# A change to a kernel

A Trainium2 kernel in raw Bass. Each change is traced through the code before it is run; then its result is given, and at the end why.

## The inputs

From the reference program:

~~~python
kernel_name = 'mk_flamingo_gated_d2_seqx_r8_c8ef26'
~~~

The reference program's inputs, by name, type and shape:

~~~text
x: float32 [64, 64, 128]
ctx_2048: float32 [64, 64, 256]
mask_BxS2_if0: int32 [64, 64]
g_xattn: float32 [2]
g_ffn: float32 [2]
L0_xattn_w_qkv: float32 [384, 128]
L0_xattn_w_proj: float32 [128, 128]
L0_xattn_b_proj: float32 [128]
L0_ffn_gate_w: float32 [128, 8]
L0_ffn_sh_gate: float32 [128, 256]
L0_ffn_sh_up: float32 [128, 256]
L0_ffn_sh_down: float32 [256, 128]
L0_ffn_rt_gate: float32 [8, 128, 256]
L0_ffn_rt_up: float32 [8, 128, 256]
L0_ffn_rt_down: float32 [8, 256, 128]
L1_xattn_W_in: float32 [128, 128]
L1_xattn_b_in: float32 [128]
L1_xattn_g_res: float32 [128]
L1_xattn_g_init: float32 [256]
L1_ffn_router_w: float32 [8, 128]
L1_ffn_router_b: float32 [8]
L1_ffn_expert_w: float32 [8, 128, 128]
L1_ffn_expert_b: float32 [8, 128]
~~~

## The kernel

This version passes the check below. Parts that the changes do not touch are left out, as marked.

~~~python
from contextlib import ExitStack
import numpy as np
import concourse.bass as bass
from concourse import mybir
F32 = mybir.dt.float32
F16 = mybir.dt.float16
BF16 = mybir.dt.bfloat16
I32 = mybir.dt.int32
U32 = mybir.dt.uint32
ALU = mybir.AluOpType
ACT = mybir.ActivationFunctionType
AX = mybir.AxisListType
ds = bass.ds
P = 128
CREDIT = 2
TURN = 4
EPS = 1e-5
class Tile:
    def __init__(self, n, turn=None, unroll=TURN):
        self.n, self.turn = n, turn
        self.t = n if turn is None else n + unroll * turn
        self.pair = n // 2 if turn is None else n // 2 + unroll // 2 * turn
        self.quad = n // 4 if turn is None else n // 4 + turn
        self.par, self.slot = n % 2, n % 4
    def cols(self, width):
        return ds(self.t * width, width)
    def done(self, per_tile=1, event=0):
        return (self.t + CREDIT) * per_tile + event + 1
    def freed(self, per_tile=1, event=0, back=None):
        back = CREDIT * per_tile if back is None else back
        return (self.t + CREDIT) * per_tile + event + 1 - back
    def quad_done(self, per_quad=1, event=0):
        return (self.quad + 1) * per_quad + event + 1
    def quad_freed(self, per_quad=1, event=0):
        return self.quad * per_quad + event + 1
def walk(eng, tiles, depth, step, before_loop=None, unroll=TURN):
    first = -(-depth // unroll) * unroll
    assert tiles % unroll == 0 and tiles > first
    def peeled(s):
        step(lambda lag: Tile(s - lag) if 0 <= s - lag < tiles else None)
    for s in range(first):
        peeled(s)
    if before_loop:
        before_loop()
    with eng.Fori(0, (tiles - first) // unroll) as turn:
        for k in range(unroll):
            step(lambda lag: Tile(first + k - lag, turn, unroll))
    for s in range(tiles, tiles + depth):
        peeled(s)
def walk_flat(tiles, depth, step):
    for s in range(tiles + depth):
        step(lambda lag: Tile(s - lag) if 0 <= s - lag < tiles else None)
def flamingo_gated_two_layers(nc, x, ctx_k, ctx_v_swapped, consts, gates, w_qkv, w_proj, b_proj, gate_w,
                              sh_gate_up, sh_down, rt_gate_up, rt_down, patch_mask, w_in, b_in, g_res, g_init,
                              router_w, router_b, expert_w, expert_b, out):
    NT = x.shape[1] // P
    D = P
    H, HD = 16, 8
    HG, G = 4, 4
    SEQ = 64
    E = 8
    FF = 256
    PAIRS = P // SEQ
    NS = (NT * P + E * (P - 1)) // P
    NS += -NS % TURN
    CT = 4
    NC = NT // CT
    LAGS = 6
    REGION = NT * P + P
    SPARE = NS - NT
    DW = D + 1
    AHEAD = 12
    with ExitStack() as ctx:
        def sb(name, shape, dt=F32):
            return ctx.enter_context(nc.sbuf_tensor(name, shape, dt))
        def sem(name):
            return ctx.enter_context(nc.semaphore(name))
        X = sb("X", [P, NT * D])
        CK = sb("CK", [P, NT * D])
        CV = sb("CV", [P, NT * D])
        VALL = sb("VALL", [P, NT * DW])
        CW = [P, P, P, P, E, E, NS, 1, SEQ, TURN * E, HG]
        CO = [sum(CW[:i]) for i in range(len(CW))]
        cst = sb("cst", [P, sum(CW)])
        identf, upper, ones, decay, exp_no, exp_no8, tile_start, patch_no, place_no, regions, in_group = (
            cst[:, o:o + w] for o, w in zip(CO, CW))
        ident16 = sb("ident16", [P, P], F16)
        halfneg = sb("halfneg", [P, 1])
        epsc = sb("epsc", [P, 1])
        gate = sb("gate", [P, 4])
        tgate = sb("tgate", [P, 4])
        wqkv = sb("wqkv", [P, 3 * D])
        wproj = sb("wproj", [P, D])
        bproj = sb("bproj", [P, D])
        st = sb("st", [P, 2, 6])
        mv = sb("mv", [P, 2, 2])
# ... lines 97 to 111 left out
        on = sb("on", [P, 2, D])
        onT = sb("onT", [P, 2, P])
        spare = stack.rearrange("p s w h c -> p (s w h c)").bitcast(F32)
        def twin(k):
            return spare[:, k * 2 * D:(k + 1) * 2 * D].rearrange("p (s d) -> p s d", s=2)
        XN2 = VALL.rearrange("p (t d) -> p t d", d=DW)
        XNT = sb("XNT", [P, NT * P])
        gatew = sb("gatew", [P, 64])
# ... lines 120 to 127 left out
        before = sb("before", [P, TURN, E], BF16)
# ... lines 129 to 133 left out
        places = sb("places", [P, NT], U32)
# ... lines 135 to 153 left out
        YS = sb("YS", [P, 4, D])
# ... lines 155 to 171 left out
        vv, nm, roots, shifts = (sb(n, [P, 2, 2]) for n in ("vv", "nm", "roots", "shifts"))
# ... lines 173 to 187 left out
        DP = CV
# ... lines 189 to 195 left out
        ROWS = E * REGION + SPARE * P
        sorted_x = nc.dram_tensor("sorted_x", (ROWS, DW), F32).ap()
        sorted_y = nc.dram_tensor("sorted_y", (NS * P, D), F32).ap()
        plugs = nc.dram_tensor("plugs", (NT * PAIRS, SEQ), F32).ap()
        PS = ctx.enter_context(nc.psum_tensor("PS", [P, 8, 512], F32))
        def hi_twice(par, w):
            at = stack[:, par, w, :, 0:16 if w == 0 else 32].rearrange("p h (c d) -> p h c d", c=2)
            return at[:, :, :, 0:8]
        def twice_over(src):
            return src.unsqueeze(2).to_broadcast([P, H, 2, HD])
        def bank16(b):
            return PS[:, b, :].bitcast(F16)
        TILE_CHUNKS = [(0, 2), (2, 8), (8, NT)]
# ... lines 209 to 215 left out
        gates_ready = sem("gates_ready")
        names = ("stats moments normed var_eps rstd_ready bias_added hi_ready v_kept lo_ready "
                 "ctx_hi v_half ctx_stacked xnT_done qkv_done xnT_kept qk_turned ctx_turned q_kept q_spread "
                 "k_kept ctx_kept scored maxed max_turned max_kept scored_t exped v_spread averaged "
                 "o_kept o_turned recip_ready o_normed on_turned on_kept projected x_updated")
        S = {n: sem("a_" + n) for n in names.split()}
        shift_placed = [sem("a_shift_placed0"), sem("a_shift_placed1")]
        for n in "stats moments var_eps copied normed kept xnT_done xnT_kept routed".split():
            S["r_" + n] = sem("r_" + n)
        more_in = sem("more_in")
        mask_in = sem("mask_in")
        ends_here = sem("ends_here")
        ends_step = sem("ends_step")
        late_in = sem("late_in")
        late_ready = sem("late_ready")
        shd_ready = sem("shd_ready")
        bias_ready = sem("bias_ready")
        for n in "choice faded summed ranked placed score".split():
            S["k_" + n] = sem("k_" + n)
        rank_consts = sem("rank_consts")
        all_counted = sem("all_counted")
        sort_step = sem("sort_step")
        tails_known = sem("tails_known")
        places_known = sem("places_known")
        rows_known = sem("rows_known")
        texp_ready = sem("texp_ready")
        spare_zero = sem("spare_zero")
        tails_zero = sem("tails_zero")
        scattered = sem("scattered")
        for n in "gated lifted acted down added".split():
            S["h_" + n] = sem("h_" + n)
        xs_in = [sem(f"xs_in{c}") for c in range(4)]
        for n in "turned turned_kept lifted gated acted act_turned act_kept down kept".split():
            S["e_" + n] = sem("e_" + n)
        stored = [sem(f"stored{c}") for c in range(4)]
        y_in = [sem(f"y_in{c}") for c in range(NT // 4)]
        squared = sem("squared")
        sq_summed = sem("sq_summed")
        swap_in = sem("swap_in")
        crms_step = sem("crms_step")
        plug_step = sem("plug_step")
        plug_out = sem("plug_out")
        plug_in = sem("plug_in")
        for n in "hp_ready depooled dp_kept picked placed put".split():
            S["c_" + n] = sem("c_" + n)
        for n in ("x2 stats moments vars roots means shifts hn_ready hnT_done hnT_kept added mixed x3 stats2 moments2 "
                  "normed xnT_done xnT_kept routed choice spread mask_turned mask_kept masked "
                  "summed out_ready").split():
            S["l_" + n] = sem("l_" + n)
        out_done = sem("out_done")
        block = ctx.enter_context(nc.Block())
        def arrived(eng, sems, tile):
            if tile is not None and tile.turn is None:
                for c, (lo, _) in enumerate(TILE_CHUNKS):
                    if tile.n == lo:
                        eng.wait_ge(sems[c], 16)
                        eng.nop(nofuse=True)
        def quad_credit(eng, *entries):
            for name, per_quad in entries:
                eng.sem_inc(S[name], per_quad)
        def credit(eng, *entries):
            for name, per_tile in entries:
                eng.sem_inc(S[name], CREDIT * per_tile)
        @block.sync
        def _(sp):
            sp.dma_start(X[:, 0:2 * D], x[:, 0:2 * D]).then_inc(x_in[0], 16)
            sp.dma_start(cst[:], consts).then_inc(consts_in, 16)
            sp.dma_start(CK[:, 0:2 * D], ctx_k[:, 0:2 * D]).then_inc(ck_in[0], 16)
            sp.dma_start(wqkv[:], w_qkv).then_inc(weights_in, 16)
            sp.dma_start(gate[:], gates).then_inc(consts_in, 16)
# ... lines 286 to 297 left out
            def step(stage):
                a = stage(3)
                if a:
                    sp.wait_ge(S["max_kept"], a.done())
                    for hg in range(HG):
                        sp.dma_start(qbd[32 * hg + 24:32 * hg + 25, a.slot, :, hg, :],
                                     mT[HG * hg:HG * hg + G, a.par, :]).then_inc(shift_placed[a.par], 16)
# ... lines 305 to 313 left out
            def load_and_store(stage):
                l, d = stage(0), stage(7)
                if l:
                    if not (l.turn is None and l.n < 4):
                        sp.wait_ge(S["e_acted"], l.freed(back=4))
                    row = sp.value_load(rows_of[0:1, ds(l.t, 1)], min_val=0, max_val=ROWS - P)
                    sp.dma_start(xs[:, l.slot, :], sorted_x[ds(row, P)]).then_inc(xs_in[l.slot], 16)
                if d:
                    sp.wait_ge(S["e_kept"], d.done())
                    sp.dma_start(sorted_y[ds(d.t * P, P)], YS[:, d.slot, :]).then_inc(stored[d.slot], 16)
            walk(sp, NS, 7, load_and_store)
            def store_out(stage):
                o = stage(12)
                if o:
                    sp.wait_ge(S["l_out_ready"], o.done())
                    sp.dma_start(out[:, o.cols(D)], X[:, o.cols(D)]).then_inc(out_done, 16)
            walk(sp, NT, 12, store_out)
            sp.wait_ge(out_done, 16 * NT)
        @block.gpsimd
        def _(pool):
            credit(pool, ("rstd_ready", 1), ("var_eps", 1), ("bias_added", 1), ("v_spread", 1),
                   ("v_half", 1), ("r_copied", 1), ("r_var_eps", 1),
                   ("r_kept", 1))
            quad_credit(pool, ("k_score", 2), ("k_summed", 4))
            credit(pool, *((n, 1) for n in "l_x2 l_vars l_roots l_means l_shifts l_added".split()))
            pool.memset(halfneg[:], -0.5)
            pool.memset(epsc[:], EPS)
            pool.memset(two_eps[:, 0:1], EPS * EPS / (1 + EPS))
            pool.memset(two_eps[:, 1:2], EPS)
            pool.memset(minus[:], -1.0)
            pool.memset(halves[:], -0.5)
            pool.memset(stack[:], 0.0)
            pool.memset(vp[:], 1.0).then_inc(pool_consts, 1)
            pool.wait_ge(pool_consts, 1)
            pool.memset(stack[:, :, 1:3, :, 24:25], 1.0)
            pool.memset(zeros[:], 0.0).then_inc(pool_consts, 1)
            pool.wait_ge(pool_consts, 2)
            late_loads = ((shd, sh_down), (rdn, rt_down), (w1, expert_w), (winT, w_in), (gres, g_res),
                          (rw1, router_w), (rb1, router_b), (b1, expert_b),
                          *((ginit4[:, q * D:q * D + D], g_init) for q in range(CT)),
                          *((binB4[:, q * D:q * D + D], b_in) for q in range(CT)), (rgu, rt_gate_up))
            def step(stage):
                l, f, a, m, c, b, k, e, o = (stage(i) for i in (0, 1, 4, 7, 9, 12, 13, 14, 16))
                if m:
                    pool.wait_ge(S["r_moments"], m.done())
                    pool.tensor_tensor(ve2[:, m.par:m.par + 1], mv2[:, m.par, 1:2], epsc[:], ALU.add)\
                        .then_inc(S["r_var_eps"], 1)
                    pool.tensor_copy(mvr[:, ds(m.t, 1)], mv2[:, m.par, 0:1])
                    pool.wait_ge(S["r_var_eps"], m.done())
                    pool.tensor_tensor(rstdr[:, ds(m.t, 1)], ve2[:, m.par:m.par + 1], halfneg[:], ALU.pow)\
                        .then_inc(S["r_copied"], 1)
                if a:
# ... lines 366 to 370 left out
                    for half in range(2):
# ... lines 372 to 376 left out
                        pool.tensor_copy(vp[rows, a.par, half, :, 0:HD],
                                         XN2[rows, a.t, 0:D].rearrange("p (h d) -> p h d", h=H))
                        pool.tensor_copy(vp[rows, a.par, 1 - half, :, 0:HD],
                                         CV[rows, a.cols(D)].rearrange("p (h d) -> p h d", h=H))\
                            .then_inc(S["v_spread" if half else "v_half"], 1)
                    pool.wait_ge(S["v_spread"], a.done())
                if l:
                    pool.wait_ge(S["moments"], l.done())
                    pool.tensor_tensor(ve[:, l.par:l.par + 1], mv[:, l.par, 1:2], epsc[:], ALU.add)\
                        .then_inc(S["var_eps"], 1)
# ... lines 387 to 389 left out
                if f:
                    pool.wait_ge(S["normed"], f.done())
                    if f.turn is None and f.n == 0:
                        pool.wait_ge(weights_ready, 3)
                    xt = X[:, f.cols(D)]
                    pool.tensor_tensor(xt, xt, bproj[:], ALU.add).then_inc(S["bias_added"], 1)
                if c:
                    pool.wait_ge(S["r_normed"], c.done())
                    pool.tensor_copy(XN2[:, c.t, 0:D], xr[:, c.par, :]).then_inc(S["r_kept"], 1)
                if k and k.slot == 3:
                    pool.wait_ge(S["k_faded"], k.quad_done())
                    pool.tensor_scalar(den[:], faded[:], 1.0, None, ALU.add).then_inc(S["k_score"], 1)
                    pool.wait_ge(S["k_score"], k.quad_done(2, 0))
                    pool.tensor_tensor(XN2[:, 4 * k.quad:4 * k.quad + 4, D], den[:], minus[:, 0:1].to_broadcast([P, TURN]),
                                       ALU.pow).then_inc(S["k_score"], 1)
                if b and b.slot == 3:
                    if b.quad == 0:
                        pool.wait_ge(rank_consts, 1)
                    pool.wait_ge(S["k_choice"], b.quad_done(5, 4))
# ... lines 409 to 418 left out
                if o:
                    pool.wait_ge(S["k_placed"], o.quad_done(2, 1))
                    pool.wait_ge(S["k_score"], o.quad_done(2, 1))
                    pool.wait_ge(S["r_kept"], o.done())
                    pool.indirect_dma_start(out=sorted_x,
                                            out_offset=bass.IndirectOffsetOnAxis(ap=posu[:, o.t:o.t + 1], axis=0),
                                            in_=XN2[:, o.t, :], in_offset=None).then_inc(scattered, 16)
                if l and 2 <= l.n < 12:
                    for dst, src in late_loads[2 * l.n - 4:2 * l.n - 2]:
# ... lines 428 to 431 left out
            walk_flat(NT, 16, step)
            pool.wait_ge(late_in, 16 * 17)
            for w, k in ((rdn, 2), (ginit4, 1), (binB4, 1), (w1, 3)):
                pool.tensor_scalar(w[:], w[:], tgate[:, k:k + 1], None, ALU.mult).then_inc(late_ready, 1)
            pool.wait_ge(plug_step, 2)
            pool.dma_start(plugs, pm[:, 3, :]).then_inc(plug_out, 16)
            pool.wait_ge(plug_out, 16)
            pool.wait_ge(S["h_down"], Tile(NC - 1).done())
            for q in range(PAIRS):
                rows = slice(SEQ * q, SEQ * q + SEQ)
                pool.dma_start(plug[rows].rearrange("p (t s) -> p t s", t=NT),
                               plugs.rearrange("(t q) s -> q t s", q=PAIRS)[q:q + 1].to_broadcast([SEQ, NT, SEQ]))\
                    .then_inc(plug_in, 16)
            pool.wait_ge(sq_summed, 2 * NC + 2)
            for q in range(PAIRS):
                pool.dma_start(ssv[SEQ * q:SEQ * q + SEQ, 1, :], ssv[SEQ * (1 - q):SEQ * (2 - q), 0, :])\
                    .then_inc(swap_in, 16)
            pool.wait_ge(swap_in, 32)
            pool.tensor_tensor(crms[:], ssk[:], ssv[:, 1, :], ALU.add).then_inc(crms_step, 1)
            pool.wait_ge(crms_step, 1)
            pool.tensor_scalar(crms[:], crms[:], 0.5 / D, EPS, ALU.mult, ALU.add).then_inc(crms_step, 1)
            pool.wait_ge(crms_step, 2)
            pool.tensor_tensor(crms[:], crms[:], halfneg[:].to_broadcast([P, NT]), ALU.pow).then_inc(crms_step, 1)
            def gather(t):
                pool.indirect_dma_start(out=XN2[:, t, 0:D], out_offset=None, in_=sorted_y,
                                        in_offset=bass.IndirectOffsetOnAxis(ap=places[:, t:t + 1], axis=0))\
                    .then_inc(y_in[t // 4], 16)
            pool.wait_ge(places_known, 1)
            for done in stored:
                pool.wait_ge(done, 16 * (NS // 4))
            for t in range(AHEAD):
                gather(t)
            def last_step(stage):
                x, v, f, a = (stage(i) for i in (0, 2, 4, 6))
                if x:
                    if x.t + AHEAD < NT:
                        gather(x.t + AHEAD)
                    if x.slot == 0:
                        pool.wait_ge(y_in[x.quad], 64)
                    pool.tensor_tensor(X[:, x.cols(D)], X[:, x.cols(D)], XN2[:, x.t, 0:D], ALU.add)\
                        .then_inc(S["l_x2"], 1)
                if v or a:
                    turn = v.done() if v else a.done() + 4
                    both = slice(0 if v else 1, 2 if a else 1)
                    par = (v or a).par
                    if v:
                        pool.wait_ge(S["l_moments"], v.done())
                        pool.wait_ge(S["l_hn_ready"], v.freed())
                    if a:
                        pool.wait_ge(S["l_moments2"], a.done())
                        pool.wait_ge(S["l_normed"], a.freed())
                    pool.tensor_tensor(vv[:, par, both], mm[:, par, both, 1], two_eps[:, both], ALU.add)\
                        .then_inc(S["l_vars"], 1)
                    pool.tensor_tensor(nm[:, par, both], mm[:, par, both, 0], minus[:, both], ALU.mult)\
                        .then_inc(S["l_means"], 1)
                    pool.wait_ge(S["l_vars"], turn)
                    pool.tensor_tensor(roots[:, par, both], vv[:, par, both], halves[:, both], ALU.pow)\
                        .then_inc(S["l_roots"], 1)
                    pool.wait_ge(S["l_means"], turn)
                    pool.wait_ge(S["l_roots"], turn)
                    pool.tensor_tensor(shifts[:, par, both], nm[:, par, both], roots[:, par, both], ALU.mult)\
                        .then_inc(S["l_shifts"], 1)
                if f:
                    pool.wait_ge(S["l_hn_ready"], f.done())
                    if f.turn is None and f.n == 0:
                        pool.wait_ge(S["c_put"], Tile(NC - 1).done())
                    pool.tensor_tensor(X[:, f.cols(D)], X[:, f.cols(D)], DP[:, f.cols(D)], ALU.add)\
                        .then_inc(S["l_added"], 1)
            walk_flat(NT, 12, last_step)
        @block.scalar
        def _(act):
            credit(act, ("xnT_kept", 1), ("exped", 4), ("on_kept", 1), ("hi_ready", 1), ("v_kept", 1),
                   ("max_kept", 1), ("o_kept", 1), ("ctx_hi", 1), ("q_kept", 1), ("ctx_kept", 1),
                   ("r_xnT_kept", 1))
# ... lines 506 to 508 left out
            def ctx_hi(f):
                arrived(act, ck_in, f)
                act.wait_ge(S["ctx_turned"], f.freed())
                nc.scalar.copy(hi_twice(f.par, 2), twice_over(CK[:, f.cols(D)].rearrange("p (h d) -> p h d", h=H)))\
                    .then_inc(S["ctx_hi"], 1)
            def exp_chunk(b, j):
                act.wait_ge(S["scored_t"], b.done(4, j))
                act.wait_ge(S["averaged"], b.freed(4, j, back=4))
                nc.scalar.activation(pexp[:, j, :], PS[:, 2 + j % 2, :], ACT.Exp).then_inc(S["exped"], 1)
            def step(stage):
# ... lines 519 to 547 left out
                if f:
# ... lines 549 to 553 left out
                    last.then_inc(S["hi_ready"], 1)
                    nc.scalar.copy(XN2[:, ds(f.t, 1), 0:D], PS[:, 4, 3 * P:4 * P].unsqueeze(1)).then_inc(S["v_kept"], 1)
                if b:
                    exp_chunk(b, 2)
                if c:
                    act.wait_ge(S["r_routed"], c.freed())
                    act.wait_ge(S["r_xnT_done"], c.done())
                    nc.scalar.copy(xrT[:, c.par, :], PS[:, 6, 2 * P:3 * P])
                    nc.scalar.copy(XNT[:, c.cols(P)], PS[:, 6, 2 * P:3 * P]).then_inc(S["r_xnT_kept"], 1)
                if b:
                    exp_chunk(b, 3)
# ... lines 565 to 579 left out
            def shared_step(stage):
                c = stage(0)
                if c:
                    for i in range(2):
                        act.wait_ge(S["h_lifted"], c.done(2, i))
                        act.wait_ge(S["h_acted"], c.freed(2, i, back=2))
                        nc.scalar.activation(sg[:, i, :], PS[:, 2 * i, :], ACT.Silu).then_inc(S["h_gated"], 1)
# ... lines 587 to 608 left out
            walk(act, NS, 7, sorted_step)
            act.wait_ge(S["e_kept"], Tile(NS - 1).done())
            for c in range(NC):
                l = Tile(c)
                if c == 0:
                    act.wait_ge(crms_step, 3)
                    act.wait_ge(S["e_acted"], Tile(NS - 1).done())
                act.wait_ge(S["c_depooled"], l.freed())
                for q in range(CT):
# ... lines 618 to 621 left out
            def last_step(stage):
                l, f, n, b, m = (stage(i) for i in (3, 4, 7, 8, 10))
                if l:
                    act.wait_ge(S["l_hnT_done"], l.freed())
                    act.wait_ge(S["l_shifts"], l.done())
                    nc.scalar.activation(hn[:, l.par, :], X[:, l.cols(D)], ACT.Identity,
                                         bias=shifts[:, l.par, 0:1], scale=roots[:, l.par, 0:1]).then_inc(S["l_hn_ready"], 1)
                if n:
                    act.wait_ge(S["l_xnT_done"], n.freed())
                    act.wait_ge(S["l_shifts"], n.done() + 4)
                    nc.scalar.activation(xn[:, n.par, :], X[:, n.cols(D)], ACT.Identity, bias=shifts[:, n.par, 1:2],
                                         scale=roots[:, n.par, 1:2]).then_inc(S["l_normed"], 1)
                if f:
                    act.wait_ge(S["l_mixed"], f.freed())
                    act.wait_ge(S["l_hnT_done"], f.done())
                    nc.scalar.copy(hnT[:, f.par, :], PS[:, 0, 0:P]).then_inc(S["l_hnT_kept"], 1)
                if b:
                    if not (b.turn is None and b.n < 2):
                        act.wait_ge(S["l_masked"], b.freed(back=4))
                    act.wait_ge(S["l_xnT_done"], b.done())
                    nc.scalar.copy(xnT4[:, b.slot, :], PS[:, 2, 0:P]).then_inc(S["l_xnT_kept"], 1)
                if m:
                    act.wait_ge(S["l_summed"], m.freed())
                    act.wait_ge(S["l_mask_turned"], m.done())
                    nc.scalar.copy(mask1T[:, m.par, :], bank16(0)[0:E, 512:512 + P]).then_inc(S["l_mask_kept"], 1)
            walk(act, NT, 12, last_step)
        @block.vector
        def _(dve):
# ... lines 650 to 675 left out
            def rank_constants():
                dve.tensor_copy(upper16[:], upper)
                dve.tensor_copy(ones16[:], ones)
                dve.memset(before[:, 0, :], 0.0)
                dve.tensor_scalar(edges[:], exp_no, float(REGION), float(REGION), ALU.mult, ALU.add)
                dve.tensor_copy(regions16[:], regions).then_inc(rank_consts, 1)
# ... lines 682 to 696 left out
            def place(k):
                dve.wait_ge(S["k_ranked"], k.quad_done())
                dve.tensor_tensor(mine[:], ranks, onehot[:], ALU.mult).then_inc(S["k_placed"], 1)
                dve.wait_ge(S["k_placed"], k.quad_done(2, 0))
                dve.tensor_reduce(posu[:, ds(k.quad * TURN, TURN)], mine[:], AX.X, ALU.max).then_inc(S["k_placed"], 1)
            def max_chunk(a, j):
                dve.wait_ge(S["scored"], a.done(4, j))
                dve.tensor_reduce(negm[:, a.par, :, j], PS[:, j % 2, :].rearrange("p (h k) -> p h k", h=HG),
                                  AX.X, ALU.max, negate=True).then_inc(S["maxed"], 1)
            def step(stage):
# ... lines 707 to 711 left out
                if l:
                    arrived(dve, x_in, l)
                    dve.bn_stats(st[:, l.par, :], X[:, l.cols(D)]).then_inc(S["stats"], 1)
                if m:
                    dve.wait_ge(S["bias_added"], m.done())
# ... lines 717 to 728 left out
                if m:
                    dve.wait_ge(S["x_updated"], m.done())
                    dve.nop(nofuse=True)
                    dve.bn_stats(str_[:, m.par, :], X[:, m.cols(D)]).then_inc(S["r_stats"], 1)
                if f:
                    dve.wait_ge(S["ctx_hi"], f.done())
# ... lines 735 to 741 left out
                if l:
                    dve.wait_ge(S["stats"], l.done())
                    dve.nop(nofuse=True)
                    dve.bn_aggr(mv[:, l.par, :], st[:, l.par, :]).then_inc(S["moments"], 1)
                if s:
                    dve.wait_ge(S["q_kept"], s.done())
# ... lines 748 to 791 left out
            def then(ins):
                chained[0] += 1
                ins.then_inc(sort_step, 1)
                dve.wait_ge(sort_step, chained[0])
# ... lines 796 to 820 left out
            then(dve.tensor_reduce(back[:], beyond, AX.X, ALU.add))
            dve.tensor_tensor(places[:], posf[:], back[:], ALU.subtract).then_inc(places_known, 1)
            def shared_step(stage):
                c, d = stage(0), stage(1)
# ... lines 825 to 831 left out
                if d:
                    dve.wait_ge(S["h_down"], d.done())
                    xc = X[:, ds(d.t * CT * D, CT * D)]
                    dve.tensor_tensor(xc, PS[:, 4 + d.par, :], xc, ALU.add).then_inc(S["h_added"], 1)
            def all_pairs(part):
                lo, hi = part * SEQ // 2, part * SEQ // 2 + SEQ // 2
                if not part:
                    dve.wait_ge(ends_step, 6)
                dve.tensor_tensor(pcmp[:, lo:hi], ends16[:, 1, lo:hi].unsqueeze(2).to_broadcast([SEQ, SEQ // 2, SEQ]),
                                  ends16[:, 0, :].unsqueeze(1).to_broadcast([SEQ, SEQ // 2, SEQ]), ALU.is_equal)\
                    .then_inc(ends_here, 1)
            def any_of_half(w, seen):
                dve.wait_ge(ends_here, seen)
                into = pcmp[:, :, 0:w] if w > 1 else pm[:, 1, :].unsqueeze(2)
                dve.tensor_tensor(into, pcmp[:, :, 0:w], pcmp[:, :, w:2 * w], ALU.max).then_inc(ends_here, 1)
            def boundaries():
                dve.wait_ge(ends_here, 8)
                dve.tensor_tensor_scan(pm[:, 2, :], onesf[0:SEQ, 0:SEQ], pm[:, 1, :], -1.0, ALU.mult, ALU.add)\
                    .then_inc(plug_step, 1)
                dve.wait_ge(plug_step, 1)
                dve.tensor_scalar(pm[:, 3, :], pm[:, 2, :], 0.0, float(SEQ - 1), ALU.max, ALU.min).then_inc(plug_step, 1)
# ... lines 853 to 872 left out
            def sorted_step(stage):
                l, s, d = stage(0), stage(3), stage(6)
                if d:
                    dve.wait_ge(S["e_down"], d.done())
                    if not (d.turn is None and d.n < 4):
                        dve.wait_ge(stored[d.slot], 16 * d.quad)
                    dve.tensor_copy(YS[:, d.slot, :], PS[:, 6 + d.par, 0:D]).then_inc(S["e_kept"], 1)
                if s:
# ... lines 881 to 892 left out
            def context_step(stage):
# ... lines 894 to 899 left out
                    dve.wait_ge(S["c_placed"], l.freed())
                    for q in range(PAIRS):
                        rows = slice(SEQ * q, SEQ * q + SEQ)
                        last = dve.tensor_scalar(
                            pick[rows, l.par, :].rearrange("p (t s) -> p t s", t=CT)[:, :, SEQ * q:SEQ * q + SEQ],
                            plug[rows, l.n * CT * SEQ:(l.n + 1) * CT * SEQ].rearrange("p (t s) -> p t s", t=CT),
                            patch_no[rows], None, ALU.is_equal)
                    last.then_inc(S["c_picked"], 1)
                if f:
                    if f.n == 0:
                        dve.wait_ge(S["e_act_turned"], Tile(NS - 1).done())
                        dve.wait_ge(late_ready, 4)
                    dve.wait_ge(S["c_placed"], f.freed())
                    dve.wait_ge(S["c_depooled"], f.done())
                    dve.tensor_tensor(dp[:, f.par, :], PS[:, f.par, :], ginit4[:], ALU.mult).then_inc(S["c_dp_kept"], 1)
                if a:
                    dve.wait_ge(S["c_placed"], a.done())
                    dve.tensor_tensor(DP[:, a.n * CT * D:(a.n + 1) * CT * D], PS[:, 2 + a.par, :], binB4[:], ALU.add)\
                        .then_inc(S["c_put"], 1)
            for c in range(NC + 2):
                context_step(lambda lag: Tile(c - lag) if 0 <= c - lag < NC else None)
            def last_step(stage):
                w, a, r, m, o = (stage(i) for i in (1, 6, 9, 10, 12))
                if w:
                    dve.wait_ge(S["l_x2"], w.done())
                    dve.bn_stats(st[:, w.par, :], X[:, w.cols(D)]).then_inc(S["l_stats"], 1)
                if a:
                    dve.wait_ge(S["l_added"], a.done())
                    dve.wait_ge(S["l_mixed"], a.done())
                    dve.tensor_tensor(X[:, a.cols(D)], PS[:, 1, 0:D], X[:, a.cols(D)], ALU.add).then_inc(S["l_x3"], 1)
                if w:
                    dve.wait_ge(S["l_shifts"], w.freed())
                    dve.wait_ge(S["l_stats"], w.done())
                    dve.nop(nofuse=True)
                    dve.bn_aggr(mm[:, w.par, 0, :], st[:, w.par, :]).then_inc(S["l_moments"], 1)
                if r:
                    dve.wait_ge(S["l_routed"], r.done())
                    dve.tensor_tensor(lg1[:, r.par, :], PS[:, 3, 0:E], rb1[:], ALU.add).then_inc(S["l_choice"], 1)
                if a:
                    dve.wait_ge(S["l_x3"], a.done())
                    dve.nop(nofuse=True)
                    dve.bn_stats(str_[:, a.par, :], X[:, a.cols(D)]).then_inc(S["l_stats2"], 1)
                if r:
                    dve.wait_ge(S["l_choice"], r.done(6, 0))
                    dve.nop(nofuse=True)
                    dve.max(mx8[:, r.par, :], lg1[:, r.par, :]).then_inc(S["l_choice"], 1)
                if a:
                    dve.wait_ge(S["l_shifts"], a.freed() + 4)
                    dve.wait_ge(S["l_stats2"], a.done())
                    dve.nop(nofuse=True)
                    dve.bn_aggr(mm[:, a.par, 1, :], str_[:, a.par, :]).then_inc(S["l_moments2"], 1)
                if r:
                    dve.wait_ge(S["l_choice"], r.done(6, 1))
                    dve.nop(nofuse=True)
                    dve.max_index(ix8[:, r.par, :], mx8[:, r.par, :], lg1[:, r.par, :]).then_inc(S["l_choice"], 1)
                if m:
                    dve.wait_ge(S["l_spread"], m.done())
                    dve.wait_ge(S["l_summed"], m.freed())
                    dve.tensor_tensor(z[:, m.par], PS[:, 4:6, :].rearrange("p b (e t) -> p (b e) t", t=P),
                                      xnT4[:, m.slot, :].unsqueeze(1).to_broadcast([P, E, P]), ALU.mult)\
                        .then_inc(S["l_masked"], 1)
                if r:
                    dve.wait_ge(S["l_choice"], r.done(6, 2))
                    dve.tensor_copy(ixf[:, r.par, :], ix8[:, r.par, 0:2]).then_inc(S["l_choice"], 1)
                if o:
                    dve.wait_ge(S["l_summed"], o.done())
                    dve.tensor_tensor(X[:, o.cols(D)], PS[:, 6 + o.par, 0:D], X[:, o.cols(D)], ALU.add)\
                        .then_inc(S["l_out_ready"], 1)
                if r:
                    dve.wait_ge(S["l_mask_turned"], r.freed())
                    dve.wait_ge(S["l_spread"], r.freed())
                    dve.wait_ge(S["l_choice"], r.done(6, 3))
                    dve.tensor_scalar(mask1[:, r.par, 0, :], exp_no, ixf[:, r.par, 0:1], None, ALU.is_equal)\
                        .then_inc(S["l_choice"], 1)
                    dve.wait_ge(S["l_choice"], r.done(6, 4))
                    dve.scalar_tensor_tensor(out=mask1[:, r.par, 1, :], in0=exp_no, scalar=ixf[:, r.par, 1:2],
                                             in1=mask1[:, r.par, 0, :], op0=ALU.is_equal, op1=ALU.add)\
                        .then_inc(S["l_choice"], 1)
            walk(dve, NT, 12, last_step)
        @block.tensor
        def _(pe):
# ... lines 981 to 986 left out
            def scores_for_max(a, j):
                if j == 0:
                    pe.wait_ge(S["q_spread"], a.done())
                    pe.wait_ge(S["k_kept"], a.done())
                    pe.wait_ge(S["ctx_kept"], a.done())
                pe.wait_ge(S["maxed"], a.freed(4, j, back=2))
                for hg in range(HG):
                    for b in range(2):
                        last = nc.tensor.matmul(PS[64 * b:64 * b + 64, j % 2, hg * P:hg * P + P],
                                                qbd[:, a.slot, j, hg, 64 * b:64 * b + 64], kt[:, a.slot, b, j, :],
                                                start=True, stop=True)
                last.then_inc(S["scored"], 1)
            def scores_by_key(b, j):
                if j == 0:
                    pe.wait_ge(shift_placed[b.par], 64 * (b.pair + 1))
                pe.wait_ge(S["exped"], b.freed(4, j, back=2))
                seq = j // 2
                for g2 in range(2):
                    g = 2 * (j % 2) + g2
                    last = nc.tensor.matmul(PS[:, 2 + j % 2, 256 * g2:256 * g2 + 256], kt[:, b.slot, seq, g, :],
                                            qbd[:, b.slot, g, :, SEQ * seq:SEQ * seq + SEQ], start=True, stop=True)
                last.then_inc(S["scored_t"], 1)
# ... lines 1009 to 1022 left out
            def ranks(tiles):
                return PS[:, 6, 3 * P + TURN * E:3 * P + (TURN + tiles) * E]
            def turn_stack(s, w, bank, col, done):
                for g in range(G):
                    last = nc.tensor.transpose(
                        bank16(bank)[:, col + g * P:col + (g + 1) * P],
                        stack[:, s.par, w, g * HG:g * HG + HG, :].rearrange("p h c -> p (h c)"), ident16[:])
                if done:
                    last.then_inc(S[done], 1)
# ... lines 1032 to 1119 left out
            credit(pe, *((n, 1) for n in ("h_down e_turned e_act_turned e_lifted e_down c_depooled c_placed l_hnT_done "
                                          "l_mixed l_xnT_done l_routed l_spread l_mask_turned l_summed").split()),
                   ("h_lifted", 2))
            pe.wait_ge(S["x_updated"], Tile(NT - 1).done())
            pe.wait_ge(S["k_summed"], Tile(NT - 1).quad_done(4, 3))
            pe.wait_ge(S["k_placed"], Tile(NT - 1).quad_done(2, 0))
            nc.tensor.matmul(ranks(1), ones16[:], regions16[:, 0:E], start=True, stop=False)
            nc.tensor.matmul(ranks(1), ones16[:], before[:, 0, :], start=False, stop=True).then_inc(all_counted, 1)
            pe.wait_ge(more_in, 16)
            def shared_step(stage):
                c, d = stage(0), stage(1)
                if c:
                    if c.turn is None and c.n == 0:
                        pe.wait_ge(S["r_xnT_kept"], Tile(NT - 1).done())
                    for i in range(2):
                        pe.wait_ge(S["h_acted"], c.freed(2, i, back=2))
# ... lines 1136 to 1139 left out
                if d:
                    if d.turn is None and d.n == 0:
                        pe.wait_ge(shd_ready, 1)
                    pe.wait_ge(S["h_acted"], d.done(2, 1))
                    pe.wait_ge(S["h_added"], d.freed())
                    for q in range(CT):
                        for i in range(2):
# ... lines 1147 to 1155 left out
            expert_of = [pe.alloc_register(f"expert_of_slot{k}") for k in range(4)]
            pe.wait_ge(S["h_added"], Tile(NC - 1).done())
            def sorted_step(stage):
                f, s, a, b = (stage(i) for i in range(2, 6))
# ... lines 1160 to 1165 left out
                if f:
                    pe.wait_ge(S["e_turned_kept"], f.freed())
                    pe.wait_ge(xs_in[f.slot], 16 * (f.quad + 1))
                    nc.tensor.transpose(PS[:, f.par, 0:P], xs[:, f.slot, 0:D], identf).then_inc(S["e_turned"], 1)
                if b:
# ... lines 1171 to 1190 left out
            walk(pe, NS, 7, sorted_step)
            pe.wait_ge(S["e_kept"], Tile(NS - 1).done())
            def context_step(stage):
                f, s = stage(0), stage(1)
# ... lines 1195 to 1208 left out
            for c in range(NC + 1):
                context_step(lambda lag: Tile(c - lag) if 0 <= c - lag < NC else None)
            pe.wait_ge(S["c_put"], Tile(NC - 1).done())
            pe.wait_ge(bias_ready, 3)
            def last_step(stage):
                f, s, b, r, m, y = (stage(i) for i in (4, 5, 8, 9, 10, 11))
                if r:
                    pe.wait_ge(S["l_choice"], r.freed(6, 0, back=6))
                    pe.wait_ge(S["l_xnT_kept"], r.done())
                    nc.tensor.matmul(PS[:, 3, 0:64], xnT4[:, r.slot, :], rw1[:], start=True, stop=True)\
                        .then_inc(S["l_routed"], 1)
                if m:
                    pe.wait_ge(S["l_masked"], m.freed(back=1))
                    pe.wait_ge(S["l_choice"], m.done(6, 5))
                    for e in range(E):
                        last = nc.tensor.matmul(PS[:, 4 + e // 4, e % 4 * P:e % 4 * P + P],
                                                mask1[:, m.par, 1, e:e + 1].to_broadcast([P, P]), ident16[:],
                                                start=True, stop=True)
                    last.then_inc(S["l_spread"], 1)
                if f:
                    pe.wait_ge(S["l_hnT_kept"], f.freed(back=1))
                    if m:
                        pe.wait_ge(S["l_mask_kept"], m.freed(back=1))
                    pe.wait_ge(S["l_hn_ready"], f.done())
                    nc.tensor.transpose(PS[:, 0, 0:P], hn[:, f.par, :], identf).then_inc(S["l_hnT_done"], 1)
                if s:
                    pe.wait_ge(S["l_x3"], s.freed(back=1))
                    pe.wait_ge(S["l_hnT_kept"], s.done())
                    nc.tensor.matmul(PS[:, 1, 0:D], hnT[:, s.par, :], winT[:], start=True, stop=True)\
                        .then_inc(S["l_mixed"], 1)
                if b:
                    pe.wait_ge(S["l_xnT_kept"], b.freed(back=1))
                    pe.wait_ge(S["l_normed"], b.done())
                    nc.tensor.transpose(PS[:, 2, 0:P], xn[:, b.par, :], identf).then_inc(S["l_xnT_done"], 1)
                if y:
                    pe.wait_ge(S["l_out_ready"], y.freed())
                    pe.wait_ge(S["l_masked"], y.done())
                    for e in range(E):
                        nc.tensor.matmul(PS[:, 6 + y.par, 0:D], z[:, y.par, e, :], w1[:, e * D:e * D + D],
                                         start=(e == 0), stop=False)
                if m:
                    pe.wait_ge(*((S["l_hnT_kept"], f.done()) if f else (S["l_mask_kept"], m.freed(back=1))))
                    nc.tensor.transpose(bank16(0)[0:E, 512:512 + P], mask1[:, m.par, 1, :], ident16[:])\
                        .then_inc(S["l_mask_turned"], 1)
                if y:
                    pe.wait_ge(S["l_mask_kept"], y.done())
                    nc.tensor.matmul(PS[:, 6 + y.par, 0:D], mask1T[:, y.par, :], b1[:], start=False, stop=True)\
                        .then_inc(S["l_summed"], 1)
            walk(pe, NT, 12, last_step)
def constants(ns):
# ... lines 1259 to 1266 left out
    region[0] = np.tile(np.arange(8) * 33 * P, 4)
# ... lines 1268 to 1270 left out
def kernel(**inputs):
# ... lines 1272 to 1277 left out
    def pad64(a):
        return _np.pad(a, ((0, 0), (0, 64 - a.shape[1])))
    def by_tile(a):
        return a.reshape(nt, 128, -1).transpose(1, 0, 2).reshape(128, -1)
# ... lines 1282 to 1308 left out
    args = [nc.dram_tensor(k, v.shape, _mybir.dt.from_np(v.dtype), kind="ExternalInput").ap() for k, v in arrays.items()]
    args.append(nc.dram_tensor("out_dram", (128, nt * 128), _mybir.dt.float32, kind="ExternalOutput").ap())
# ... lines 1311 to 1314 left out
~~~

## The check

Each version is built for the chip and then run in the instruction-level simulator with its race detector on. The run must end, and the outputs must be finite and agree with the reference within bounds. A version can fail by a data race, a semaphore race, a deadlock, NaN or inf, wrong values, a read of memory that it has not written, or a refusal by the build. The simulator fills memory that was never written with NaN and refuses most reads of bytes that still belong to an earlier tile. The race detector takes semaphore waits and drains, with what follows from them, as order. Queue order serves between TensorE's matmuls and transposes, except in the row-tile case below; on another engine it does not order a compute instruction's write after an earlier compute instruction's read, whatever the distance. It also counts as data races, when nothing orders them, two engines on one PSUM bank and 32-partition quadrant, reads included; two matmuls from different row tiles of one tiling mode into one bank and quadrant; and two Pool instructions in which different Q7 cores both read or both write the same 16 partitions, the cores being counted from each operand's start partition. A wait on an engine's compute instruction covers its earlier compute instructions. Most reads of SBUF or PSUM bytes last written under another tensor's name are refused, padding included.

## Change 1, to the kernel above

~~~diff
--- before.py
+++ after.py
@@ -248,7 +248,7 @@
         for n in "turned turned_kept lifted gated acted act_turned act_kept down kept".split():
             S["e_" + n] = sem("e_" + n)
         stored = [sem(f"stored{c}") for c in range(4)]
-        y_in = [sem(f"y_in{c}") for c in range(NT // 4)]
+        y_in = [sem(f"y_in{c}") for c in range(4)]
         squared = sem("squared")
         sq_summed = sem("sq_summed")
         swap_in = sem("swap_in")
@@ -258,7 +258,7 @@
         plug_in = sem("plug_in")
         for n in "hp_ready depooled dp_kept picked placed put".split():
             S["c_" + n] = sem("c_" + n)
-        for n in ("x2 stats moments vars roots means shifts hn_ready hnT_done hnT_kept added mixed x3 stats2 moments2 "
+        for n in ("stats moments vars roots means shifts hn_ready hnT_done hnT_kept added mixed x3 stats2 moments2 "
                   "normed xnT_done xnT_kept routed choice spread mask_turned mask_kept masked "
                   "summed out_ready").split():
             S["l_" + n] = sem("l_" + n)
@@ -335,7 +335,7 @@
                    ("v_half", 1), ("r_copied", 1), ("r_var_eps", 1),
                    ("r_kept", 1))
             quad_credit(pool, ("k_score", 2), ("k_summed", 4))
-            credit(pool, *((n, 1) for n in "l_x2 l_vars l_roots l_means l_shifts l_added".split()))
+            credit(pool, *((n, 1) for n in "l_vars l_roots l_means l_shifts l_added".split()))
             pool.memset(halfneg[:], -0.5)
             pool.memset(epsc[:], EPS)
             pool.memset(two_eps[:, 0:1], EPS * EPS / (1 + EPS))
@@ -453,10 +453,11 @@
             pool.wait_ge(crms_step, 2)
             pool.tensor_tensor(crms[:], crms[:], halfneg[:].to_broadcast([P, NT]), ALU.pow).then_inc(crms_step, 1)
             def gather(t):
-                pool.indirect_dma_start(out=XN2[:, t, 0:D], out_offset=None, in_=sorted_y,
-                                        in_offset=bass.IndirectOffsetOnAxis(ap=places[:, t:t + 1], axis=0))\
-                    .then_inc(y_in[t // 4], 16)
+                pool.indirect_dma_start(out=X[:, t * D:t * D + D], out_offset=None, in_=sorted_y,
+                                        in_offset=bass.IndirectOffsetOnAxis(ap=places[:, t:t + 1], axis=0),
+                                        compute_op=ALU.add).then_inc(y_in[t % 4], 16)
             pool.wait_ge(places_known, 1)
+            pool.wait_ge(S["h_added"], Tile(NC - 1).done())
             for done in stored:
                 pool.wait_ge(done, 16 * (NS // 4))
             for t in range(AHEAD):
@@ -466,10 +467,6 @@
                 if x:
                     if x.t + AHEAD < NT:
                         gather(x.t + AHEAD)
-                    if x.slot == 0:
-                        pool.wait_ge(y_in[x.quad], 64)
-                    pool.tensor_tensor(X[:, x.cols(D)], X[:, x.cols(D)], XN2[:, x.t, 0:D], ALU.add)\
-                        .then_inc(S["l_x2"], 1)
                 if v or a:
                     turn = v.done() if v else a.done() + 4
                     both = slice(0 if v else 1, 2 if a else 1)
@@ -921,7 +918,7 @@
             def last_step(stage):
                 w, a, r, m, o = (stage(i) for i in (1, 6, 9, 10, 12))
                 if w:
-                    dve.wait_ge(S["l_x2"], w.done())
+                    dve.wait_ge(y_in[w.slot], 16 * (w.quad + 1))
                     dve.bn_stats(st[:, w.par, :], X[:, w.cols(D)]).then_inc(S["l_stats"], 1)
                 if a:
                     dve.wait_ge(S["l_added"], a.done())
~~~

### Trace

1. The diff, hunk by hunk.
   - `y_in` goes from `NT // 4` semaphores to 4.
   - `x2` leaves the name list, so `S["l_x2"]` no longer exists.
   - Its entry leaves Pool's `credit` call.
   - `gather(t)` now writes `X[:, t * D:t * D + D]` with `compute_op=ALU.add` instead of writing XN2, and increments `y_in[t % 4]`. A Pool wait on `h_added` for the last chunk is added.
   - Pool's `last_step` loses the `y_in[x.quad] >= 64` wait, the add of XN2 into X, and the `l_x2` increment.
   - DVE's `bn_stats` wait becomes `y_in[w.slot] >= 16 * (w.quad + 1)`.

2. Sizes. `region[0] = np.tile(np.arange(8) * 33 * P, 4)` must match `REGION = NT * P + P`, so NT = 32. NC is 8, and there are 8 quads of tiles. The old code had 8 `y_in` semaphores, one per quad, each ending at 64. The new code has 4, each receiving 8 gathers and ending at 128.

3. Names. Do printed lines still use `l_x2`? The printed producer, credit and DVE wait are all changed together. Parts of `step`, `context_step`, `sorted_step` and others are left out, and nothing is taken from them. No printed use remains. The removal saves a semaphore and needs no new storage.

4. Is the new DMA legal? It is issued from Pool, and the Trainium skill places per-element accumulation on the software path issued from GpSimd. Both X and `sorted_y` are F32, so there is no cast. The destination is 128 partitions by 128 contiguous elements, each named once. Repeated rows in a gather source would be harmless. Nothing here is refused by a stated rule.

5. Does the accumulate read X before its earlier value is complete? The shared stage writes `xc = X[:, ds(d.t * CT * D, CT * D)]` on DVE and increments `h_added`. Pool now waits for `Tile(NC - 1).done()` = 7 + 2 + 1 = 10, where PE's credit supplies only `h_down` and the like. The credit for `h_added` is in unprinted lines, but PE uses the same target before `sorted_step` (`pe.wait_ge(S["h_added"], Tile(NC - 1).done())`). That wait orders all eight DVE writes before the gathers. X is therefore written under its own name and is ordered.

6. Are the `sorted_y` rows ready? The loop `for done in stored` waits for `16 * (NS // 4)` on each of the four semaphores, which is every store's full count. `places_known` covers the offsets. Both waits precede gather(0).

7. Does a later access of X collide with an accumulate? Pool's add of DP at lag 4 waits for `l_hn_ready`, ACT's activation waits for `l_shifts`, and those chain back through `l_moments` to DVE's `bn_stats` on that tile. So every later use of tile t depends on the DVE wait on `y_in[t % 4]`. The whole order rests on that single wait.

8. Run the Pool side. Before the walk, `for t in range(AHEAD)` issues gathers 0 to 11 with nothing between them:
   - `y_in[0]`: tiles 0, 4, 8
   - `y_in[1]`: tiles 1, 5, 9
   - `y_in[2]`: tiles 2, 6, 10
   - `y_in[3]`: tiles 3, 7, 11

   At s = 0 the walk issues gather(12), again on `y_in[0]`. No wait separates gather(0) from gather(4), gather(8) or gather(12). At s = 1 gather(13) follows. Pool's first wait in the walk is at s = 2, on `l_moments` for tile 0.

9. Run the DVE side. At its step 1, w = tile 0 has slot 0 and quad 0, so the wait is `y_in[0] >= 16`. Can increments other than gather(0)'s meet it? Gathers 0, 4, 8 and 12 can all be in flight on it, and each adds up to 16. The Trainium skill's DMA page says a transfer's 16 increments come from engines that finish independently, and that two transfers in flight on one semaphore let a wait pass before the first has landed. It asks for one semaphore per in-flight slot. Part of gather(4) can fill in for an unfinished engine of gather(0).

10. Does sharing one Pool queue restore the order? The same page says transfers on one engine and queue are not ordered in completion, and that nothing orders them across the 16 engines. Queue order therefore does not close it.

11. A middle trip. DVE's loop starts at first = 12, so w = tile 11 with turn 0 gives slot 3, quad 2 and target 48. Tile 12 gives slot 0 and target 64. At the time of the tile 12 wait, Pool may already have issued gather(16) at s = 4, on `y_in[0]` as well. What Pool has waited for by then concerns only tiles near s - 2, far behind the 12-tile lead. The ambiguity continues. At the last tile, 31, the target on `y_in[3]` is 128, the full total, which is unambiguous, but earlier targets are not.

12. Compare the other rotating semaphores. `xs_in[l.slot]` has a load that first waits for `e_acted` freed by 4 tiles, so the preceding transfer on that semaphore has been consumed. `stored[d.slot]` is waited by DVE before YS is refilled, which gates the next store. The old `y_in` waited for the complete 64 of a quad. The new `y_in` has neither a gate nor a full total.

13. Deadlock? Pool issues all gathers: x = 19 issues gather(31), and each semaphore reaches 128. DVE's targets never exceed that. Pool's first l-stage wait needs DVE tile 0, whose gather is already issued. No cycle appears.

14. Weighing. Operands, storage, the earlier X writes and progress hold. The fault is the early waits on `y_in[slot]`, which different unordered gather increments can meet from tile 0 on. The `bn_stats` read of X racing the accumulate is its consequence. In every schedule the gathers are issued without ordering, so the forecast is that the detector reports a semaphore race first, with a data race on X as the alternative label.

Verdict before the run: it fails with a semaphore race (chance of passing: 9 in 100).

### Result

The version failed with a semaphore race.

~~~text
SemaphoreRace: DVE (I-5249) waits for semaphore $208 y_in0 >= 16, which can be met by Pool (I-1711) (incremented it to 16) and also by Pool (I-1747) (incremented it to 64): on hardware the wait may pass after either.
~~~

## Trying a fix

Steps 8 and 9 found this: `y_in0` is `y_in[0]`, I-1711 is gather(0), reaching 16, and I-1747 is gather(12), the fourth there, reaching 64; I-5249 is the DVE wait for tile 0. Each gather must wait for the preceding full total on its semaphore, which cures all four semaphores.

~~~diff
--- before.py
+++ after.py
@@ -454,4 +454,6 @@
             pool.tensor_tensor(crms[:], crms[:], halfneg[:].to_broadcast([P, NT]), ALU.pow).then_inc(crms_step, 1)
             def gather(t):
+                if t >= 4:
+                    pool.wait_ge(y_in[t % 4], 16 * (t // 4))
                 pool.indirect_dma_start(out=X[:, t * D:t * D + D], out_offset=None, in_=sorted_y,
                                         in_offset=bass.IndirectOffsetOnAxis(ap=places[:, t:t + 1], axis=0),
~~~

Before gather(t), exactly t // 4 gathers have been issued on its semaphore, so Pool's wait has only one way to be met. Each later increment then follows those that DVE's wait counted, which is safe even if DVE waits later. Issued gathers finish without DVE, so no cycle arises, and totals stay at 128. The remaining risk is a hidden race on X with a left-out reader, or an effect of the accumulate itself; both look small. Chance of passing: 87 in 100.

The patched version passed the check.

The run confirms that a Pool wait before each reuse of a `y_in` semaphore ends the semaphore race, and that no second fault shows in the simulator; the patched version was not run on a chip. The patch cures the fault. It keeps the accumulating DMA and the four semaphores, and gives up overlap: with `AHEAD = 12` unchanged, at most one gather per semaphore, four in all, can be in flight.

## Why change 1 failed

The check's rule decides: a wait that different, unordered increments can meet is a race. The Trainium skill's DMA page gives the hardware reason: the 16 SDMA engines finish independently, so a later transfer's partial counts can fill an earlier target. A chip could be harmed too: `bn_stats` could read X before the accumulate lands. Before the change, each quad had its own semaphore and Pool waited for its full 64.

The trace in hindsight. The decisive steps are 8 and 9, and both hold: four gathers share `y_in[0]` with no wait between them while DVE waits there for 16.

Step 12 goes too far in "nor a full total": tiles 28 to 31 each wait for 16 * 8 = 128, the full total of their own semaphores. Only the targets 16 to 112 are partial.

Step 14 goes too far in "In every schedule the gathers are issued without ordering". That holds for gathers 0 to 14. Pool issues gather(15) at s = 3, after its wait on `l_moments` for tile 0, and so after DVE's wait on `y_in[0]` for 16. This is why gather(12), and not gather(16), is the last that could meet that wait.

Step 5 leaves the `h_added` credit to unprinted lines and leans on the PE wait with the same target; the patched version keeps Pool's wait, and no race on X is reported. Step 14's alternative, a data race on X, would follow from the same ambiguous wait, and the patched version does not show it. That pass also settles, for the checker, the doubts about the accumulating DMA's operands and about deadlock.

To carry over. When a change rotates DMA completions over fewer semaphores, count how many transfers can be in flight on each one. For each partial total that is waited on, look at the transfers which the wait does not count: each must be ordered after that wait, or after the full landing of the transfers that it counts.
